# A change to a kernel

A Trainium2 kernel in Tile for eight cores. Each change is traced through the code before it is run; then its result is given, and at the end why.

## The inputs

From the reference program:

~~~python
kernel_name = 'mk_cond_seq_d2_seqx_r4_335717'
~~~

The reference program's inputs, by name, type and shape, before any split over the cores:

~~~text
x: bfloat16 [4, 512, 256]
cond_2048: bfloat16 [4, 512]
mask_BxSx1_fk1: bfloat16 [4, 512, 1]
mask_BxS_ff1: bfloat16 [4, 512]
L0_cond_ln_w: bfloat16 [256]
L0_cond_ln_b: bfloat16 [256]
L0_cond_Wq: bfloat16 [256, 256]
L0_cond_bq: bfloat16 [256]
L0_cond_Wk: bfloat16 [256, 256]
L0_cond_bk: bfloat16 [256]
L0_cond_Wv: bfloat16 [256, 256]
L0_cond_bv: bfloat16 [256]
L0_cond_W_emb: bfloat16 [512, 512]
L0_cond_b_emb: bfloat16 [512]
L0_cond_ln2_w: bfloat16 [256]
L0_cond_ln2_b: bfloat16 [256]
L0_cond_W_out: bfloat16 [256, 256]
L0_cond_b_out: bfloat16 [256]
L1_cond_norm_w: bfloat16 [256]
L1_cond_norm_b: bfloat16 [256]
L1_cond_q_w: bfloat16 [256, 256]
L1_cond_q_b: bfloat16 [256]
L1_cond_k_w: bfloat16 [256, 256]
L1_cond_k_b: bfloat16 [256]
L1_cond_v_w: bfloat16 [256, 256]
L1_cond_v_b: bfloat16 [256]
L1_cond_emb_w: bfloat16 [512, 512]
L1_cond_emb_b: bfloat16 [512]
L1_cond_sb_norm_w: bfloat16 [256]
L1_cond_sb_norm_b: bfloat16 [256]
L1_cond_out_w: bfloat16 [256, 256]
L1_cond_out_b: bfloat16 [256]
~~~

## The kernel

This version passes the check below.

~~~python
import concourse.bass as bass
from concourse import mybir
from concourse.libnrt import CoreAddress, get_dma_mask_from_physical
from concourse.replica_groups import logical_to_physical_core_id
BF = mybir.dt.bfloat16
F32 = mybir.dt.float32
ACTF = mybir.ActivationFunctionType
ALU = mybir.AluOpType
AX = mybir.AxisListType
PAIR = ("core_a", "core_b")
SHIFT = 40.0
RLO, RHI = 1e-30, 1e20
def input_shard_spec():
    return {
        "x": (PAIR, "hbm", None),
        "cond_2048": (PAIR, None),
        "mask_BxSx1_fk1": (PAIR, "hbm", None),
        "mask_BxS_ff1": (PAIR, "hbm"),
    }
def _phys(arm, rank):
    return logical_to_physical_core_id(arm.logical - arm.logical % 8 + rank, arm.node_id_4)
def _route(arm, rank):
    dst = _phys(arm, rank)
    a = CoreAddress.from_physical(dst)
    mask = get_dma_mask_from_physical(_phys(arm, arm.logical % 8), dst)
    return dict(pid=a.pnc, routing_id=a.rid, dma_engine_mask=mask)
def _to_rank0_total(arm):
    dst = _phys(arm, 0)
    return sum(bin(get_dma_mask_from_physical(_phys(arm, r), dst)).count("1") for r in range(8))
def kernel(tc, ins, outs):
    with tc.sbuf_pool(name="sb", bufs=1) as sb, tc.psum_pool(name="ps", bufs=1) as psp:
        _body(tc, ins, outs[0], sb, psp)
def _body(tc, ins, out, sb, psp):
    nc = tc.nc
    V, S, G, T = nc.vector, nc.scalar, nc.gpsimd, nc.tensor
    ET = mybir.EngineType
    count = [0]
    def sbt(shape, dt, name):
        return sb.tile(shape, dt, name=name, tag=name)
    def ps(bank, shape, dt=F32):
        count[0] += 1
        n = f"p{count[0]}"
        return psp.tile(shape, dt, name=n, tag=n, offset=bank * 2048)
    eb = sbt([128, 2, 4], F32, "eb")
    ap_ = sbt([128, 2, 128], BF, "ap")
    kp = sbt([128, 2, 2, 256], BF, "kp")
    ve = sbt([128, 4, 16, 17], BF, "ve")
    all0 = sbt([128, 8, 256], BF, "all0")
    all1 = sbt([128, 8, 256], BF, "all1")
    def col(name, n=2):
        t = sbt([128, n], BF, "c_" + name)
        nc.sync.dma_start(out=t[:], in_=ins[name].rearrange("(c p) -> p c", p=128))
        return t
    def row(name, n=256):
        t = sbt([128, n], BF, "r_" + name)
        nc.sync.dma_start(out=t[:], in_=ins[name].rearrange("(o n) -> o n", o=1).broadcast_to([128, n]))
        return t
    def wt(name, k=2, n=256):
        t = sbt([128, k, n], BF, "w_" + name)
        nc.sync.dma_start(out=t[:], in_=ins[name].rearrange("(c p) n -> p c n", p=128))
        return t
    x = sbt([128, 2, 256], BF, "x")
    nc.sync.dma_start(out=x[:], in_=ins["x"][0].rearrange("(t p) d -> p t d", p=128))
    lnw0 = col("L0_cond_ln_w")
    lnb0 = col("L0_cond_ln_b")
    cnd = sbt([128, 4], BF, "cnd")
    nc.sync.dma_start(out=cnd[:], in_=ins["cond_2048"][0].rearrange("(c p) -> p c", p=128))
    m0 = ins["mask_BxSx1_fk1"][0].rearrange("t o -> (t o)")
    mkb = sbt([128, 256], BF, "mkb")
    nc.sync.dma_start(out=mkb[:], in_=m0.rearrange("(o n) -> o n", o=1).broadcast_to([128, 256]))
    wk0 = wt("L0_cond_Wk")
    wq0 = wt("L0_cond_Wq")
    bq0 = row("L0_cond_bq")
    wv0 = wt("L0_cond_Wv")
    bv0 = row("L0_cond_bv")
    mkc0 = sbt([128, 2], BF, "mkc0")
    nc.sync.dma_start(out=mkc0[:], in_=m0.rearrange("(t p) -> p t", p=128))
    wemb0 = wt("L0_cond_W_emb", 4, 512)
    bemb0 = col("L0_cond_b_emb", 4)
    bout0 = row("L0_cond_b_out")
    ln2w0 = col("L0_cond_ln2_w")
    ln2b0 = col("L0_cond_ln2_b")
    wout0 = wt("L0_cond_W_out")
    lnw1 = col("L1_cond_norm_w")
    lnb1 = col("L1_cond_norm_b")
    wk1 = wt("L1_cond_k_w")
    wq1 = wt("L1_cond_q_w")
    qb1 = col("L1_cond_q_b")
    wv1 = wt("L1_cond_v_w")
    bv1 = row("L1_cond_v_b")
    mkc1 = sbt([128, 2], BF, "mkc1")
    nc.sync.dma_start(out=mkc1[:], in_=ins["mask_BxS_ff1"][0].rearrange("(t p) -> p t", p=128))
    ln2w1 = row("L1_cond_sb_norm_w")
    ln2b1 = row("L1_cond_sb_norm_b")
    bout1 = row("L1_cond_out_b")
    wemb1 = wt("L1_cond_emb_w", 4, 512)
    bemb1 = row("L1_cond_emb_b", 512)
    wout1 = wt("L1_cond_out_w")
    ident = sbt([128, 128], BF, "ident")
    G.memset(ident[:], 0.0)
    G.affine_select(out=ident[:], in_=ident[:], compare_op=ALU.not_equal, fill=1.0, base=0,
                    pattern=[[-1, 128]], channel_multiplier=1)
    zero = sbt([128, 512], BF, "zero")
    V.memset(zero[:], 0.0)
    ones = sbt([128, 128], BF, "ones")
    V.memset(ones[:], 1.0)
    mhalf = sbt([128, 1], F32, "mhalf")
    V.memset(mhalf[:], -0.5)
    bdm = sbt([128, 128], F32, "bdm")
    V.memset(bdm[:], 0.0)
    ind = sbt([128, 4], BF, "ind")
    V.memset(ind[:], 0.0)
    for j in range(4):
        V.memset(bdm[32 * j:32 * j + 32, 32 * j:32 * j + 32], 1.0)
        V.memset(ind[32 * j:32 * j + 32, j:j + 1], 1.0)
    par = sbt([128, 2], F32, "par")
    for i in range(2):
        V.tensor_reduce(par[:, i:i + 1], ident[:].rearrange("p (a b c) -> p a b c", a=4, b=2)[:, :, i, :],
                        AX.XY, ALU.add)
    cc_cm = tc.collective(replica_groups=[list(range(8))],
                          shared_outs=[eb[:, 1, :], ap_[:], kp[:, 1], ve[:, 2:4], all0[:], all1[:]], sems=7)
    cc = cc_cm.__enter__()
    def exchange(dst, src, sem):
        for arm in tc.SwitchCoreId([ET.Pool], n=128):
            cc.remote_dma(dst, src, remote_sem=cc.sems[sem], **_route(arm, (arm.logical % 8) ^ 1))
        cc.wait_inc(cc.sems[sem], 16, acquire=[dst])
    def warm(bank, k, n=512):
        d = ps(bank, [128, 512])
        for _ in range(k):
            T.matmul(d[:, 0:n], zero[:, 0:128], zero[:, 0:n], start=True, stop=True)
    def tof(eng, c, n, name):
        t = sbt([128, n], F32, name)
        if eng is S:
            S.copy(t[:], c)
        else:
            eng.tensor_copy(t[:], c)
        return t
    class Stats:
        def __init__(self, src, name, pr=slice(0, 128)):
            self.src, self.pr = src, pr
            self.st = sbt([128, 6], F32, name + "st")
            self.mv = sbt([128, 2], F32, name + "mv")
            self.rs = sbt([128, 1], F32, name + "rs")
        def bn(self):
            V.bn_stats(self.st[self.pr], self.src)
            return self
        def aggr(self):
            V.bn_aggr(self.mv[self.pr], self.st[self.pr])
            return self
        def rstd(self):
            V.tensor_scalar(self.mv[self.pr, 1:2], self.mv[self.pr, 1:2], 1e-5, None, ALU.add)
            G.tensor_tensor(self.rs[self.pr], self.mv[self.pr, 1:2], mhalf[self.pr], ALU.pow)
            return self
        def __getitem__(self, i):
            return (self.mv, self.rs)[i][self.pr]
    def stats(src, name):
        return Stats(src, name).bn().aggr().rstd()
    def norm(dst, src, ms):
        V.tensor_scalar(dst, src, ms[0][:, 0:1], ms[1], ALU.subtract, ALU.mult)
    with tc.manual_schedule(engines={ET.PE, ET.Activation, ET.DVE, ET.Pool}):
        warm(7, 9)
        lw0 = tof(S, lnw0[:], 2, "lw0")
        lb0 = tof(S, lnb0[:], 2, "lb0")
        cth = sbt([128, 4], F32, "cth")
        sc = sbt([128, 4], BF, "sc")
        scb = sbt([128, 4, 128], BF, "scb")
        S.activation(cth[:], cnd[:], ACTF.Tanh, scale=0.5)
        mbb = sbt([128, 256], F32, "mbb")
        S.activation(mbb[:], mkb[:], ACTF.Copy, bias=-1e6, scale=1e6)
        def ln_T(srcs, w, b, dst, nm, filler):
            h = sbt([128, 2, 256], BF, nm + "h")
            ms = [stats(srcs[t], f"{nm}{t}") for t in range(2)]
            p = [[ps(2 * t + d, [128, 128], BF) for d in range(2)] for t in range(2)]
            for t in range(2):
                norm(h[:, t, :], srcs[t], ms[t])
                for d in range(2):
                    T.transpose(p[t][d][:], h[:, t, d * 128:(d + 1) * 128], ident[:])
                filler(t)
            for t in range(2):
                tk = slice(t * 128, (t + 1) * 128)
                V.tensor_scalar(dst[:, 0, tk], p[t][0][:], w[:, 0:1], b[:, 0:1], ALU.mult, ALU.add)
                S.activation(dst[:, 1, tk], p[t][1][:], ACTF.Identity, bias=b[:, 1:2], scale=w[:, 1:2])
        x0 = sbt([128, 2, 256], BF, "x0")
        ln_T([x[:, 0, :], x[:, 1, :]], lw0, lb0, x0, "l0", lambda t: warm(7, 1))
        def proj_tok(p, w, xs, t, brow):
            T.matmul(p, ident[:], brow[:], start=True, stop=False)
            for d in range(2):
                T.matmul(p, xs[:, d, t * 128:(t + 1) * 128], w[:, d, :], start=False, stop=d == 1)
        G.tensor_scalar(cth[:], cth[:], 1.0, 0.5, ALU.add, ALU.mult)
        G.tensor_tensor(sc[:], cth[:], cnd[:], ALU.mult)
        mk0 = tof(G, mkc0[:], 2, "mk0")
        G.tensor_copy(scb[:], sc[:].unsqueeze(2).broadcast_to([128, 4, 128]))
        pkT = [ps(4 + c, [128, 256]) for c in range(2)]
        for t in range(2):
            for c in range(2):
                for d in range(2):
                    T.matmul(pkT[c][:, t * 128:(t + 1) * 128], wk0[:, d, c * 128:(c + 1) * 128],
                             x0[:, d, t * 128:(t + 1) * 128], start=d == 0, stop=d == 1)
        pq = [ps(6 + t, [128, 256]) for t in range(2)]
        pv = [ps(t, [128, 256]) for t in range(2)]
        for t in range(2):
            proj_tok(pq[t][:], wq0, x0, t, bq0)
        for t in range(2):
            proj_tok(pv[t][:], wv0, x0, t, bv0)
        kT = sbt([128, 2, 256], F32, "kT")
        kmx = sbt([128, 2], F32, "kmx")
        ekT = sbt([128, 2, 256], BF, "ekT")
        for c in range(2):
            V.tensor_tensor_reduce(kT[:, c, :], pkT[c][:], mbb[:], 1.0, -3e38, ALU.add, ALU.max, kmx[:, c:c + 1])
            V.tensor_scalar(eb[:, 0, c:c + 1], kmx[:, c:c + 1], -1.0, None, ALU.mult)
            S.activation(ekT[:, c, :], kT[:, c, :], ACTF.Exp, bias=eb[:, 0, c:c + 1], scale=1.0,
                         accum_out=eb[:, 0, 2 + c:3 + c])
        exchange(eb[:, 1, :], eb[:, 0, :], 0)
        qmx = sbt([128, 2, 8], F32, "qmx")
        qs = sbt([128, 2, 8, 32], F32, "qs")
        qe = sbt([128, 2, 256], BF, "qe")
        def qsub(t):
            pqt = pq[t][:].rearrange("p (h d) -> p h d", d=32)
            V.tensor_reduce(qmx[:, t, :], pqt, AX.X, ALU.max)
            V.tensor_tensor(qs[:, t], pqt, qmx[:, t, :].unsqueeze(2).broadcast_to([128, 8, 32]), ALU.subtract)
        pke = [ps(2 + c, [128, 2, 128], BF) for c in range(2)]
        ke = sbt([128, 2, 2, 128], BF, "ke")
        vv = sbt([128, 2, 256], BF, "vv")
        for c in range(2):
            for t in range(2):
                T.transpose(pke[c][:, t, :], ekT[:, c, t * 128:(t + 1) * 128], ident[:])
        qsub(0)
        S.activation(vv[:, 0, :], pv[0][:], ACTF.Copy, scale=mk0[:, 0:1])
        V.tensor_copy(ke[:, 0], pke[0][:])
        S.copy(ke[:, 1], pke[1][:])
        S.activation(vv[:, 1, :], pv[1][:], ACTF.Copy, scale=mk0[:, 1:2])
        qsub(1)
        pc0 = ps(5, [128, 4])
        pa = ps(4, [128, 2, 128])
        for g in range(2):
            for t in range(2):
                T.matmul(pa[:, g, :], ke[:, g, t, :], vv[:, t, g * 128:(g + 1) * 128], start=t == 0, stop=t == 1)
        for t in range(2):
            S.activation(qe[:, t, :], qs[:, t].rearrange("p h d -> p (h d)"), ACTF.Exp)
        ff = sbt([128, 2, 2], F32, "ff")
        tot = sbt([128, 2], F32, "tot")
        fs = sbt([128, 2, 2], F32, "fs")
        V.tensor_tensor(tot[:], eb[:, 0, 0:2], eb[:, 1, 0:2], ALU.min)
        V.tensor_tensor(ff[:], tot[:].unsqueeze(1).broadcast_to([128, 2, 2]), eb[:, :, 0:2], ALU.subtract)
        S.activation(ff[:], ff[:], ACTF.Exp)
        ao = sbt([128, 2, 128], BF, "ao")
        V.tensor_tensor(ao[:], pa[:], bdm[:].unsqueeze(1).broadcast_to([128, 2, 128]), ALU.mult)
        exchange(ap_[:], ao[:], 1)
        for j in range(4):
            for k in range(4):
                T.matmul(pc0[:, j:j + 1], wemb0[:, k, j * 128:(j + 1) * 128], sc[:, k:k + 1], start=k == 0, stop=k == 3)
        pqe = [ps(6 + g, [128, 256], BF) for g in range(2)]
        qeT = sbt([128, 2, 256], BF, "qeT")
        for g in range(2):
            for t in range(2):
                T.transpose(pqe[g][:, t * 128:(t + 1) * 128], qe[:, t, g * 128:(g + 1) * 128], ident[:])
        V.tensor_tensor(fs[:], ff[:], eb[:, :, 2:4], ALU.mult)
        V.tensor_tensor(tot[:], fs[:, 0, :], fs[:, 1, :], ALU.add)
        V.reciprocal(tot[:], tot[:])
        V.tensor_copy(qeT[:, 0, :], pqe[0][:])
        S.copy(qeT[:, 1, :], pqe[1][:])
        V.tensor_tensor(fs[:], ff[:], tot[:].unsqueeze(1).broadcast_to([128, 2, 2]), ALU.mult)
        pqs = ps(2, [128, 2, 2, 4])
        rq = sbt([128, 2, 2, 4], F32, "rq")
        for t in range(2):
            for g in range(2):
                T.matmul(pqs[:, t, g, :], qeT[:, g, t * 128:(t + 1) * 128], ind[:], start=True, stop=True)
        qT = sbt([128, 2, 2, 256], BF, "qT")
        for g in range(2):
            V.tensor_scalar(qT[:, 0, g, :], qeT[:, g, :], fs[:, 0, g:g + 1], None, ALU.mult)
        for g in range(2):
            V.tensor_scalar(qT[:, 1, g, :], qeT[:, g, :], fs[:, 1, g:g + 1], None, ALU.mult)
        V.reciprocal(rq[:], pqs[:])
        def cond_mm(p, wemb, bemb, ks):
            if 0 in ks:
                T.matmul(p[:], ident[:], bemb[:], start=True, stop=False)
            for k in ks:
                T.matmul(p[:], scb[:, k, :], wemb[:, k, :], start=False, stop=k == 3)
        def cond_ab(p, w2, b2, nm):
            e = sbt([128, 512], F32, nm + "e")
            A = sbt([128, 256], F32, nm + "A")
            B = sbt([128, 256], F32, nm + "B")
            V.tensor_scalar(e[:, 0:256], p[:, 0:256], 0.5, 0.5, ALU.mult, ALU.add)
            V.tensor_scalar(e[:, 256:512], p[:, 256:512], 0.5, None, ALU.mult)
            G.tensor_tensor(A[:], e[:, 0:256], w2[:], ALU.mult)
            G.tensor_tensor(B[:], e[:, 0:256], b2[:], ALU.mult)
            G.tensor_tensor(B[:], B[:], e[:, 256:512], ALU.add)
            return A, B
        e0 = sbt([128, 4], F32, "e0")
        A0 = sbt([128, 2], F32, "A0")
        B0 = sbt([128, 2], F32, "B0")
        V.tensor_tensor(e0[:], pc0[:], bemb0[:], ALU.add)
        G.tensor_scalar(A0[:], e0[:, 0:2], 1.0, None, ALU.add)
        G.tensor_tensor(B0[:], A0[:], ln2b0[:], ALU.mult)
        G.tensor_tensor(A0[:], A0[:], ln2w0[:], ALU.mult)
        G.tensor_tensor(B0[:], B0[:], e0[:, 2:4], ALU.add)
        py = [ps(t, [128, 2, 128]) for t in range(2)]
        for t in range(2):
            T.matmul(py[t][:].rearrange("p g l -> p (g l)"), zero[:, 0:128], zero[:, 0:256], start=True, stop=False,
                     skip_group_check=True)
        for t in range(2):
            for g in range(2):
                T.matmul(py[t][:, g, :], qT[:, 0, g, t * 128:(t + 1) * 128], ao[:, g, :], start=False, stop=False,
                         skip_group_check=True)
        for t in range(2):
            for g in range(2):
                T.matmul(py[t][:, g, :], qT[:, 1, g, t * 128:(t + 1) * 128], ap_[:, g, :], start=False, stop=True,
                         skip_group_check=True)
        class StyleU:
            def __init__(self, y, AB, nm, pr=slice(0, 128)):
                self.y, self.AB, self.pr = y, AB, pr
                self.ms = Stats(y, nm, pr)
                self.za = sbt([128, 256], F32, nm + "za")
                self.u = sbt([128, 256], BF, nm + "u")
            def center(self):
                V.scalar_tensor_tensor(self.za[self.pr], self.y, self.ms[0][:, 0:1], self.AB[0][self.pr],
                                       ALU.subtract, ALU.mult)
                return self
            def finish(self):
                V.scalar_tensor_tensor(self.u[self.pr], self.za[self.pr], self.ms[1], self.AB[1][self.pr],
                                       ALU.mult, ALU.add)
                return self.u
        def style_u(y, AB, nm):
            su = StyleU(y, AB, nm)
            su.ms.bn().aggr().rstd()
            return su.center()
        def style_tr(u, banks):
            pp = [ps(b, [128, 2, 128], BF) for b in banks]
            for p in pp:
                for d in range(2):
                    T.transpose(p[:, d, :], u[:, d * 128:(d + 1) * 128], ident[:])
            return pp
        def style_th(pp, nm):
            th = sbt([128, 2, 128], F32, nm + "t")
            S.activation(th[:], pp[0][:], ACTF.Tanh)
            return th
        def style_out(pp, th, wout, bank, nm):
            hT = sbt([128, 2, 128], BF, nm + "hT")
            V.scalar_tensor_tensor(hT[:], th[:], 1.0, pp[1][:], ALU.add, ALU.mult)
            po = ps(bank, [128, 256])
            for d in range(2):
                T.matmul(po[:], hT[:, d, :], wout[:, d, :], start=d == 0, stop=d == 1)
            return po
        def residual(dst, po, base):
            V.scalar_tensor_tensor(dst, po[:], 0.5, base, ALU.mult, ALU.add)
        x1 = sbt([128, 2, 256], F32, "x1")
        yn = sbt([128, 2, 256], F32, "yn")
        def y_norm(t):
            V.tensor_tensor(yn[:, t, :].rearrange("p (h l) -> p h l", h=8),
                            py[t][:].rearrange("p g (h l) -> p (g h) l", h=4),
                            rq[:, t].rearrange("p g h -> p (g h)").unsqueeze(2).broadcast_to([128, 8, 32]), ALU.mult)
        zn = sbt([128, 2, 256], BF, "zn")
        h0 = sbt([128, 2, 2, 128], BF, "h0")
        pz0 = [[ps(b, [128, 128], BF) for b in bs] for bs in ((2, 3), (5, 6))]
        def z_tr(t, ms):
            norm(zn[:, t, :], yn[:, t, :], ms)
            for d in range(2):
                T.transpose(pz0[t][d][:], zn[:, t, d * 128:(d + 1) * 128], ident[:])
        def z_out(t):
            for d in range(2):
                S.activation(h0[:, t, d, :], pz0[t][d][:], ACTF.Silu, bias=B0[:, d:d + 1], scale=A0[:, d:d + 1])
            for d in range(2):
                T.matmul(po0[t][:], h0[:, t, d, :], wout0[:, d, :], start=False, stop=d == 1)
        def o_pre(t):
            T.matmul(po0[t][:], ident[:], x[:, t, :], start=True, stop=False)
            T.matmul(po0[t][:], ident[:], bout0[:], start=False, stop=False)
        po0 = [ps(4, [128, 256])]
        o_pre(0)
        y_norm(0)
        ms0 = Stats(yn[:, 0, :], "s00").bn()
        y_norm(1)
        ms0.aggr().rstd()
        ms1 = Stats(yn[:, 1, :], "s01").bn().aggr().rstd()
        z_tr(0, ms0)
        po0.append(ps(0, [128, 256]))
        o_pre(1)
        z_tr(1, ms1)
        z_out(0)
        z_out(1)
        warm(1, 3)
        junk = sbt([128, 1], F32, "junk")
        S.activation(junk[:], mhalf[:], ACTF.Exp)
        lw1 = tof(G, lnw1[:], 2, "lw1")
        lb1 = tof(G, lnb1[:], 2, "lb1")
        mk1 = tof(G, mkc1[:], 2, "mk1")
        qbp = sbt([128, 2, 2], F32, "qbp")
        for c in range(2):
            for i in range(2):
                G.tensor_tensor(qbp[:, c, i:i + 1], qb1[:, c:c + 1], par[:, i:i + 1], ALU.mult)
        G.tensor_copy(ve[:, 0:2, :, 16], mkc1[:].unsqueeze(2).broadcast_to([128, 2, 16]))
        xo = sbt([128, 2, 256], BF, "xo")
        h1 = sbt([128, 2, 256], BF, "h1")
        pt = [[ps(b, [128, 128], BF) for b in bs] for bs in ((6, 7), (2, 5))]
        def l1_tr(t):
            for d in range(2):
                T.transpose(pt[t][d][:], h1[:, t, d * 128:(d + 1) * 128], ident[:])
        def l1_ev(t):
            tk = slice(t * 128, (t + 1) * 128)
            V.tensor_scalar(xo[:, 0, tk], pt[t][0][:], lw1[:, 0:1], lb1[:, 0:1], ALU.mult, ALU.add)
            S.activation(xo[:, 1, tk], pt[t][1][:], ACTF.Identity, bias=lb1[:, 1:2], scale=lw1[:, 1:2])
        m0_ = Stats(po0[0][:], "l10").bn().aggr().rstd()
        m1_ = Stats(po0[1][:], "l11").bn().aggr().rstd()
        norm(h1[:, 0, :], po0[0][:], m0_)
        S.copy(x1[:, 0, :], po0[0][:])
        l1_tr(0)
        l1_ev(0)
        norm(h1[:, 1, :], po0[1][:], m1_)
        qp = sbt([128, 2, 2, 256], BF, "qp")
        def proj(p, w, c, t):
            for d in range(2):
                T.matmul(p, w[:, d, c * 128:(c + 1) * 128], xo[:, d, t * 128:(t + 1) * 128], start=d == 0, stop=d == 1)
        def q_proj(bank, c, t):
            p = ps(bank, [128, 128])
            proj(p[:], wq1, c, t)
            return p
        def k_proj(bank, t):
            p = ps(bank, [128, 2, 128])
            for c in range(2):
                proj(p[:, c, :], wk1, c, t)
            return p
        def q_dve(p, c, i, t):
            V.tensor_scalar(qp[:, c, i, t * 128:(t + 1) * 128], p[:], par[:, i:i + 1], qbp[:, c, i:i + 1], ALU.mult,
                            ALU.add)
        def q_act(p, c, i, t):
            S.activation(qp[:, c, i, t * 128:(t + 1) * 128], p[:], ACTF.Identity, bias=qbp[:, c, i:i + 1],
                         scale=par[:, i:i + 1])
        def k_dve(p, t):
            V.tensor_copy(kp[:, 0, :, t * 128:(t + 1) * 128], p[:])
        pq1 = q_proj(1, 1, 0)
        pq0 = q_proj(4, 0, 0)
        pk0 = k_proj(3, 0)
        l1_tr(1)
        for i in range(2):
            q_act(pq1, 1, i, 0)
        for i in range(2):
            q_dve(pq0, 0, i, 0)
        k_dve(pk0, 0)
        l1_ev(1)
        S.copy(x1[:, 1, :], po0[1][:])
        fin = [sbt([128, 256], BF, f"fin{n}") for n in range(4)]
        chunks = [(0, 0, 128), (1, 0, 64), (1, 64, 64)]
        whole = lambda kh, c: [(0, kh, c, g, (0, 1)) for g in range(4)]
        half = lambda ch, kh, mts: [(ch, kh, c, g, mts) for g in range(4) for c in range(2)]
        both = (0, 1)
        units = (half(0, 0, (0,)) + half(0, 0, (1,)) + whole(1, 0) + whole(1, 1) + half(1, 0, both) +
                 half(1, 1, both) + half(2, 0, both) + half(2, 1, both))
        width = lambda u: 2 * len(u[4]) * chunks[u[0]][2]
        groups, cap, used = [[]], 3, 0
        for u in units:
            w = width(u)
            if used + w > 512 * cap:
                groups.append([])
                cap, used = 5 - cap, 0
            groups[-1].append((used, u))
            used += w
        last = len(groups) - 1
        done = [max(i for i, gr in enumerate(groups) if any(u[0] == ch for _, u in gr)) for ch in range(3)]
        yb = [ps(0, [128, 16, 17]), ps(1, [128, 8, 2, 17])]
        def qk(i):
            odd = i % 2
            n = max(o + width(u) for o, u in groups[i])
            p = ps(5 - 2 * odd, [128, 1536 - 512 * odd])
            P = sb.tile([128, 1536], BF, name=f"P{i}", tag="P", bufs=4)
            for k in range(2):
                for o, (ch, kh, c, g, mts) in groups[i]:
                    if k >= len(mts):
                        continue
                    mt = mts[k]
                    nt, t0, w = chunks[ch]
                    T.matmul(p[:, o + 2 * w * k:o + 2 * w * (k + 1)],
                             kp[32 * g:32 * g + 32, kh, c, mt * 128:(mt + 1) * 128],
                             qp[32 * g:32 * g + 32, c, :, nt * 128 + t0:nt * 128 + t0 + w], start=True, stop=True,
                             tile_position=(32 * g, 0))
            S.activation(P[:, 0:n], p[:, 0:n], ACTF.Exp, bias=-SHIFT)
            return P
        def av(i, P):
            for o, (ch, kh, c, g, mts) in groups[i]:
                for k, mt in enumerate(mts):
                    if ch == 0:
                        for j in range(2):
                            h = 8 * c + 2 * g + j
                            a = o + 256 * k + 128 * j
                            T.matmul(yb[0][:, h, :], P[:, a:a + 128], ve[:, 2 * kh + mt, h, :], start=False,
                                     stop=kh == 1 and mt == 1, skip_group_check=True)
                    else:
                        h = 8 * c + 2 * g
                        a = o + 128 * k
                        T.matmul(yb[ch][:, h // 2], P[:, a:a + 128], ve[:, 2 * kh + mt, h:h + 2, :], start=False,
                                 stop=kh == 1 and mt == 1, skip_group_check=True)
        def yzero(ch):
            T.matmul(yb[ch][:].rearrange("p h l -> p (h l)" if ch == 0 else "p h j l -> p (h j l)"), zero[:, 0:128], zero[:, 0:272], start=True, stop=False,
                     skip_group_check=True)
        xb1 = sbt([128, 2, 256], F32, "xb1")
        xhl = sbt([128, 2, 2, 256], BF, "xhl")
        y1 = sbt([128, 2, 256], F32, "y1")
        ry = sbt([128, 32], F32, "ry")
        okt = sbt([128, 36], F32, "okt")
        okr = sbt([128, 2], F32, "okr")
        cl = sbt([128, 32], F32, "cl")
        flag = [sbt([1, 1], mybir.dt.int32, f"flag{n}") for n in range(2)]
        rc = [slice(16, 32), slice(0, 8), slice(8, 16)]
        def part(ch):
            nt, t0, w = chunks[ch]
            return nt, slice(t0, t0 + w)
        def range_clip(cs):
            V.tensor_scalar(cl[:, cs], ry[:, cs], RLO, RHI, ALU.max, ALU.min)
        def range_eq(cs):
            V.tensor_tensor(okt[:, cs], cl[:, cs], ry[:, cs], ALU.is_equal)
        def mask_sq():
            mm = sbt([128, 4], F32, "mm")
            V.tensor_tensor(mm[:], ve[:, :, 0, 16], ve[:, :, 0, 16], ALU.mult)
            return mm
        def mask_eq(mm):
            V.tensor_tensor(okt[:, 32:36], mm[:], ve[:, :, 0, 16], ALU.is_equal)
        def range_min():
            V.tensor_reduce(okr[:, 0:1], okt[:, 16:36], AX.X, ALU.min)
        def flag_mm(n, bank):
            pf = ps(bank, [1, 1])
            for i in range(n):
                T.matmul(pf[:], okr[:, i:i + 1], mhalf[:], start=i == 0, stop=i == n - 1)
            return pf
        def set_flag(n, pf):
            V.tensor_scalar(flag[n][:], pf[:], -64.0 * (n + 1) + 0.25, None, ALU.is_gt)
        def slow_path():
            mb = sbt([128, 4], F32, "mb")
            mh = sbt([128, 2, 4], BF, "mh")
            V.tensor_scalar(mb[:], ve[:, :, 0, 16], 1.0, 1e6, ALU.subtract, ALU.mult)
            V.tensor_copy(mh[:, 0], mb[:])
            V.tensor_tensor(mh[:, 1], mb[:], mh[:, 0], ALU.subtract)
            dg = sbt([128, 2, 4, 128], BF, "dg")
            pm = ps(7, [128, 512])
            for i in range(2):
                V.tensor_tensor(dg[:, i], ident[:].unsqueeze(1).broadcast_to([128, 4, 128]),
                                mh[:, i].unsqueeze(2).broadcast_to([128, 4, 128]), ALU.mult)
                T.matmul(pm[:], ones[:], dg[:, i].rearrange("p m n -> p (m n)"), start=i == 0, stop=i == 1)
            mbs = sbt([128, 512], F32, "mbs")
            V.tensor_copy(mbs[:], pm[:])
            mx = sbt([128, 2, 16], F32, "mx")
            for h in range(16):
                c, g, j = h // 8, h // 2 % 4, h % 2
                for nt in range(2):
                    pS = ps(2 + nt, [128, 512])
                    T.matmul(pS[:], qp[32 * g:32 * g + 32, c, j, nt * 128:(nt + 1) * 128],
                             kp[32 * g:32 * g + 32, :, c, :], start=True, stop=True, tile_position=(32 * g, 0))
                    sS = sb.tile([128, 512], F32, name=f"sS{h}{nt}", tag="sS", bufs=2)
                    V.tensor_tensor_reduce(sS[:], pS[:], mbs[:], 1.0, -3e38, ALU.add, ALU.max, mx[:, nt, h:h + 1])
            V.tensor_scalar(mx[:], mx[:], -1.0, None, ALU.mult)
            mxs = sbt([128, 2, 4, 2, 16], BF, "mxs")
            for b in range(4):
                V.tensor_copy(mxs[:, :, b, 0], mx[:])
                V.tensor_tensor(mxs[:, :, b, 1], mx[:], mxs[:, :, b, 0], ALU.subtract)
            pmt = ps(4, [128, 2, 128], BF)
            for nt in range(2):
                T.transpose(pmt[:, nt, :], mxs[:, nt].rearrange("p b i h -> p (b i h)"), ident[:])
            mT = sbt([128, 256], BF, "mT")
            V.tensor_copy(mT[:], pmt[:].rearrange("p t n -> p (t n)"))
            sel = sbt([128, 16], F32, "sel")
            V.tensor_reduce(sel[:], ident[:].rearrange("p (b h) -> p h b", b=8), AX.X, ALU.add)
            mr = sbt([128, 16, 256], BF, "mr")
            V.tensor_tensor(mr[:], mT[:].unsqueeze(1).broadcast_to([128, 16, 256]),
                            sel[:].unsqueeze(2).broadcast_to([128, 16, 256]), ALU.mult)
            vp = sbt([128, 4, 16, 32], BF, "vp")
            V.memset(vp[:], 0.0)
            V.memset(vp[:, :, :, 16], 1.0)
            V.tensor_copy(vp[:, :, :, 0:16], ve[:, :, :, 0:16])
            yT = sbt([128, 4, 256], BF, "yT")
            pyt = [ps(nt, [128, 4, 4, 32], BF) for nt in range(2)]
            for p in range(8):
                c, g, k = p // 4, p % 4, p % 2
                if k == 0:
                    pY = ps(5 + p // 2 % 2, [128, 512])
                for m in range(4):
                    kh, mt = m // 2, m % 2
                    pT = ps(2 + m % 2, [128, 512])
                    T.matmul(pT[:], kp[32 * g:32 * g + 32, kh, c, mt * 128:(mt + 1) * 128],
                             qp[32 * g:32 * g + 32, c, :, :].rearrange("p j n -> p (j n)"), start=True, stop=False,
                             tile_position=(32 * g, 0))
                    T.matmul(pT[:], ones[32 * g:32 * g + 32, :],
                             mr[32 * g:32 * g + 32, 2 * p:2 * p + 2, :].rearrange("p j n -> p (j n)"),
                             start=False, stop=True, tile_position=(32 * g, 0))
                    pe = sb.tile([128, 512], BF, name=f"pe{p}{m}", tag="pe", bufs=2)
                    S.activation(pe[:], pT[:], ACTF.Exp, bias=mb[:, m:m + 1])
                    T.matmul(pY[64 * k:64 * k + 64, :], vp[:, m, 2 * p:2 * p + 2, :].rearrange("p j l -> p (j l)"), pe[:],
                             start=m == 0, stop=m == 3, tile_position=(0, 64 * k))
                for j in range(2):
                    pr = slice(64 * k + 32 * j, 64 * k + 32 * j + 32)
                    V.tensor_copy(yT[pr, p // 2, :], pY[pr, 256 * j:256 * j + 256])
                if k == 1:
                    for nt in range(2):
                        T.transpose(pyt[nt][:, p // 2].rearrange("p k l -> p (k l)"),
                                    yT[:, p // 2, nt * 128:(nt + 1) * 128], ident[:])
            for nt in range(2):
                yn_ = pyt[nt][:].rearrange("p q k l -> p (q k) l")
                rs = sbt([128, 16], F32, f"slr{nt}")
                V.reciprocal(rs[:], yn_[:, :, 16])
                V.tensor_tensor(y1[:, nt, :].rearrange("p (h l) -> p h l", h=16), yn_[:, :, 0:16],
                                rs[:].unsqueeze(2).broadcast_to([128, 16, 16]), ALU.mult)
                us = style_u(y1[:, nt, :], AB1, f"sl{nt}").finish()
                pp = style_tr(us, (7,)) * 2
                th = style_th(pp, f"sl{nt}")
                po = style_out(pp, th, wout1, 2, f"sl{nt}")
                V.tensor_tensor(fin[2 + nt][:], po[:], xb1[:, nt, :], ALU.add)
        def y_A():
            V.reciprocal(ry[:, rc[0]], yb[0][:, :, 16])
            V.tensor_tensor(y1[:, 0, :].rearrange("p (h l) -> p h l", h=16), yb[0][:, :, 0:16],
                            ry[:, rc[0]].unsqueeze(2).broadcast_to([128, 16, 16]), ALU.mult)
            return StyleU(y1[:, 0, :], AB1, "s10")
        def y_recip(ch):
            for j in range(2):
                V.reciprocal(ry[64 * j:64 * j + 64, rc[ch]], yb[ch][64 * j:64 * j + 64, :, j, 16])
            return sbt([128, 8, 16], BF, f"yp{ch}")
        def y_half(ch, yp, j):
            pj = slice(64 * j, 64 * j + 64)
            V.tensor_tensor(yp[pj], yb[ch][pj, :, j, 0:16],
                            ry[pj, rc[ch]].unsqueeze(2).broadcast_to([64, 8, 16]), ALU.mult)
        def unfold(ch, yp, bank):
            nt, pr = part(ch)
            yu = ps(bank, [128, 8, 2, 16])
            for j in range(2):
                T.matmul(yu[pr, :, j, :], ident[:, 64 * j:64 * j + 64], yp[:], start=True, stop=True,
                         tile_position=(0, pr.start))
            return StyleU(yu[pr].rearrange("p h j l -> p (h j l)"), AB1, f"s1{ch}", pr)
        def u_tr(ch, u, bank):
            nt, pr = part(ch)
            w = pr.stop - pr.start
            pz = ps(bank, [128, 2, w], BF)
            for d in range(2):
                T.transpose(pz[:, d, :], u[pr, d * 128:(d + 1) * 128], ident[pr, pr])
            return pz
        def w_pre(ch, bank):
            nt, pr = part(ch)
            po = ps(bank, [128, 256])
            for i in range(2):
                T.matmul(po[pr], ident[:, pr], xhl[:, i, nt, :], start=i == 0, stop=False, tile_position=(0, pr.start))
            return po
        def w_out(ch, po, hT):
            nt, pr = part(ch)
            for d in range(2):
                T.matmul(po[pr], hT[:, d, :], wout1[:, d, :], start=False, stop=d == 1, tile_position=(0, pr.start))
        def silu_u(ch, pz):
            nt, pr = part(ch)
            hT = sbt([128, 2, pr.stop - pr.start], BF, f"hT{ch}")
            S.activation(hT[:], pz[:], ACTF.Silu, scale=2.0)
            return hT
        def send(chs, cond, off=0):
            for arm in tc.SwitchCoreId([ET.Pool], n=128):
                with tc.If(cond):
                    cc.rebase()
                    for ch in chs:
                        nt, pr = part(ch)
                        cc.remote_dma((all0, all1)[nt][pr, arm.logical % 8, :], fin[nt + off][pr],
                                      remote_sem=cc.sems[4 + ch], **_route(arm, 0))
        def settle(ch):
            nt, pr = part(ch)
            for arm in tc.SwitchCoreId([ET.Pool], n=128):
                if arm.logical % 8 == 0:
                    cc.wait_inc(cc.sems[4 + ch], _to_rank0_total(arm), acquire=[(all0, all1)[nt][pr]])
        Ps = {0: qk(0)}
        pk1 = k_proj(4, 1)
        k_dve(pk1, 1)
        exchange(kp[:, 1], kp[:, 0], 2)
        Ps[1] = qk(1)
        pvb = ps(0, [128, 2, 256])
        pv1 = [pvb[:, t, :] for t in range(2)]
        proj_tok(pv1[0], wv1, xo, 0, bv1)
        proj_tok(pv1[1], wv1, xo, 1, bv1)
        pqt = [q_proj(1 + c, c, 1) for c in range(2)]
        for t in range(2):
            V.tensor_scalar(ve[:, t, :, 0:16], pv1[t].rearrange("p (h l) -> p h l", h=16), mk1[:, t:t + 1], None,
                            ALU.mult)
        for c in range(2):
            for i in range(2):
                q_dve(pqt[c], c, i, 1)
        exchange(ve[:, 2:4], ve[:, 0:2], 3)
        dA, dB, dC = done
        for i in range(last + 1):
            while len(Ps) + i < min(last + 1, i + (4 if i < 4 else 3)):
                Ps[len(Ps) + i] = qk(len(Ps) + i)
            if i == 0:
                for ch in range(2):
                    yzero(ch)
                pc1 = ps(2, [128, 512])
            if i in (1, 2):
                cond_mm(pc1, wemb1, bemb1, (2 * i - 2, 2 * i - 1))
            if i == 3:
                AB1 = cond_ab(pc1, ln2w1, ln2b1, "e1")
            if i == 6:
                yb.append(ps(2, [128, 8, 2, 17]))
                yzero(2)
            if i == dB:
                pzA = u_tr(0, uA, 0)
            if i == dB + 1:
                suB = unfold(1, ypB, 1)
            av(i, Ps.pop(i))
            if i == 2:
                for t in range(2):
                    G.tensor_tensor(xb1[:, t, :], x1[:, t, :], bout1[:], ALU.add)
                G.tensor_copy(xhl[:, 0], xb1[:])
                G.tensor_tensor(xhl[:, 1], xb1[:], xhl[:, 0], ALU.subtract)
            if i == dA:
                suA = y_A()
                suA.ms.bn().aggr().rstd()
                suA.center()
                range_clip(rc[0])
                mm = mask_sq()
                uA = suA.finish()
                mask_eq(mm)
                range_eq(rc[0])
                range_min()
            if i == dB:
                ypB = y_recip(1)
                y_half(1, ypB, 0)
                y_half(1, ypB, 1)
            if i == dB + 1:
                pf0 = flag_mm(1, 4)
                suB.ms.bn()
                set_flag(0, pf0)
                flA = nc.values_load(flag[0][:], engines=[ET.Pool], min_val=0, max_val=1)
                poA = w_pre(0, 3)
                suB.ms.aggr().rstd()
                suB.center()
        thA = style_th([pzA], "s10")
        S.activation(junk[:], mhalf[:], ACTF.Silu)
        hA = sbt([128, 2, 128], BF, "hA")
        V.scalar_tensor_tensor(hA[:], thA[:], 1.0, pzA[:], ALU.add, ALU.mult)
        warm(5, 1)
        w_out(0, poA, hA)
        S.copy(fin[0][:], poA[:])
        send([0], flA == 0)
        ypC = y_recip(2)
        y_half(2, ypC, 0)
        y_half(2, ypC, 1)
        suC = unfold(2, ypC, 7)
        bc = slice(0, 16)
        range_clip(bc)
        uB = suB.finish()
        range_eq(bc)
        suC.ms.bn()
        V.tensor_reduce(okr[:, 1:2], okt[:, bc], AX.X, ALU.min)
        poB = w_pre(1, 4)
        pzB = u_tr(1, uB, 5)
        pf1 = flag_mm(2, 1)
        warm(0, 1)
        suC.ms.aggr().rstd()
        set_flag(1, pf1)
        fl1 = nc.values_load(flag[1][:], engines=[ET.Pool], min_val=0, max_val=1)
        hB = silu_u(1, pzB)
        poC = w_pre(2, 6)
        w_out(1, poB, hB)
        suC.center()
        S.copy(fin[1][0:64], poB[0:64])
        uC = suC.finish()
        pzC = u_tr(2, uC, 0)
        hC = silu_u(2, pzC)
        w_out(2, poC, hC)
        V.tensor_copy(fin[1][64:128], poC[64:128])
        send([1, 2], fl1 == 0)
        fl = nc.values_load(flag[1][:], engines=[ET.PE, ET.Activation, ET.DVE, ET.Pool], min_val=0, max_val=1)
        with tc.If(fl == 1):
            slow_path()
        send([0], flA == 1, 2)
        settle(0)
        send([1, 2], fl == 1, 2)
        settle(1)
        settle(2)
    cc_cm.__exit__(None, None, None)
    ov = out.rearrange("b (h t p) d -> t p (b h) d", h=2, t=2)
    pid = nc.sync.partition_id()
    with tc.If(pid == 0):
        nc.sync.dma_start(out=ov[0], in_=all0[:])
        for a in (0, 64):
            nc.sync.dma_start(out=ov[1][a:a + 64], in_=all1[a:a + 64])
~~~

## The check

Each version is built for the chip and then run in the instruction-level simulator with its race detector on. The run must end, and the outputs must be finite and agree with the reference within bounds. A version can fail by a data race, a semaphore race, a deadlock, NaN or inf, wrong values, a read of memory that it has not written, or a refusal by the build. The simulator fills memory that was never written with NaN and refuses most reads of bytes that still belong to an earlier tile. Tile gives a tile its slot at its first write; tiles of one tag take their slots in the order in which the code first writes them, while other ready work may be reordered; a deadlock over slots is found when the kernel is built. The race detector takes semaphore waits and drains, with what follows from them, as order. Queue order serves between TensorE's matmuls and transposes, except in the row-tile case below; on another engine it does not order a compute instruction's write after an earlier compute instruction's read, whatever the distance. It also counts as data races, when nothing orders them, two engines on one PSUM bank and 32-partition quadrant, reads included; two matmuls from different row tiles of one tiling mode into one bank and quadrant; and two Pool instructions in which different Q7 cores both read or both write the same 16 partitions, the cores being counted from each operand's start partition. A wait on an engine's compute instruction covers its earlier compute instructions. Most reads of SBUF or PSUM bytes last written under another tensor's name are refused, padding included.

## Change 1, to the kernel above

~~~diff
--- before.py
+++ after.py
@@ -401,9 +401,9 @@
         m0_ = Stats(po0[0][:], "l10").bn().aggr().rstd()
         m1_ = Stats(po0[1][:], "l11").bn().aggr().rstd()
         norm(h1[:, 0, :], po0[0][:], m0_)
-        S.copy(x1[:, 0, :], po0[0][:])
         l1_tr(0)
         l1_ev(0)
+        S.copy(x1[:, 0, :], po0[0][:])
         norm(h1[:, 1, :], po0[1][:], m1_)
         qp = sbt([128, 2, 2, 256], BF, "qp")
         def proj(p, w, c, t):
@@ -427,8 +427,8 @@
         def k_dve(p, t):
             V.tensor_copy(kp[:, 0, :, t * 128:(t + 1) * 128], p[:])
         pq1 = q_proj(1, 1, 0)
-        pq0 = q_proj(4, 0, 0)
-        pk0 = k_proj(3, 0)
+        pq0 = q_proj(3, 0, 0)
+        pk0 = k_proj(4, 0)
         l1_tr(1)
         for i in range(2):
             q_act(pq1, 1, i, 0)
@@ -663,6 +663,7 @@
         pvb = ps(0, [128, 2, 256])
         pv1 = [pvb[:, t, :] for t in range(2)]
         proj_tok(pv1[0], wv1, xo, 0, bv1)
+        Ps[2] = qk(2)
         proj_tok(pv1[1], wv1, xo, 1, bv1)
         pqt = [q_proj(1 + c, c, 1) for c in range(2)]
         for t in range(2):
~~~

### Trace

1. The diff, hunk by hunk.
 - Hunk 1: `S.copy(x1[:, 0, :], po0[0][:])` moves behind `l1_tr(0)` and `l1_ev(0)`; it reads bank 4 and writes x1 half 0.
 - Hunk 2: `pq0` goes from bank 4 to 3, and `pk0` from 3 to 4.
 - Hunk 3: `Ps[2] = qk(2)` is issued between the two `proj_tok` calls into `pvb` (bank 0). It touches banks 5 to 7, tag "P" (bufs=4), kp and qp.

2. Hunk 1: can the copy meet another engine on bank 4? DVE reads po0[0] in `bn` and in `norm(h1[:, 0, :], ...)`. ACT now runs `l1_ev(0)` first, which reads pt[0][1], a transpose of h1[:, 0], which that norm wrote. The chain DVE norm, PE transpose, ACT evacuation, ACT copy orders the two bank-4 readers, and both name the tensor po0[0], so the generated waits also cover them. The next DVE read is `norm(h1[:, 1, :], po0[1][:])`, in bank 0. The Trainium skill's PSUM page makes bank and quadrant the unit of collision; banks 0 and 4 differ.

3. Does a reader of x1[:, 0] run too early? Its first use is `G.tensor_tensor(xb1[:, t, :], x1[:, t, :], ...)` at i == 2, after the copy in the code. The dependency remains, under the same name.

4. Hunk 2: who held banks 3 and 4? Bank 3 last held pz0[0][1] (pz0[0] uses banks 2 and 3), read by ACT in `z_out(0)`. That read precedes `pq0 = q_proj(3, 0, 0)` in the code, so the new tile waits for its release. Bank 4 held po0[0]; its last access is the moved copy, still ahead of `pk0 = k_proj(4, 0)`. That copy needs only transposes issued before pq1, so PE's wait for it closes no cycle.

5. Who takes those banks next? `q_dve(pq0, 0, i, 0)` reads bank 3 and `k_dve(pk0, 0)` bank 4. Then `pk1 = k_proj(4, 1)` follows the pk0 read, which already gates `qk(0)` through kp. `qk(1)` takes `ps(3, [128, 1024])`, banks 3 and 4, after pq0's two reads and pk1's read. Shapes are at most 256 fp32, 1 KiB in one bank.

6. Hunk 3: what does group 2 hold? The caps alternate 1536, 1024, 1536. The first sixteen units are 256 wide: group 0 takes six, group 1 four, group 2 the last six. Group 2 is therefore units 2 to 7 of `half(0, 0, (1,))`: ch 0, kh 0, mt 1, g 1 to 3, c 0 and 1.

7. Are its operands written? It reads kp[:, 0, c, 128:256], written by `k_dve(pk1, 1)` above, and qp columns 0 to 127, written by `q_act`/`q_dve` with t = 0. It does not read kp[:, 1], which the peer fills, nor the t = 1 half of qp, which comes later. Nothing is unwritten.

8. Do its row tiles collide? Offsets 0, 256, ..., 1280 put g 1 in bank 5, g 2 in bank 6, g 3 in bank 7, two units each: one row tile per bank. Group 0 used g 0, 1, 2 in those banks, but the ACT Exp of group 0 must read and release its tile first, which orders the two sets.

9. Does it break the pvb accumulation? `proj_tok(pv1[0], ...)` ends with stop at d == 1 before qk(2). The later start=True for pv1[1] clears bits in bank 0, not data, and no further matmul adds to pv1[0]. qk(2) never writes bank 0. The DVE reads of pvb stay behind both projections, and bank-level tracking covers that tensor.

10. Slots and the loop: P0, P1, P2 occupy three of four slots. At i = 0, len(Ps) = 3, so `while 3 < 4` issues only qk(3), the fourth slot; then av(0) and pop(0). At i = 1 the keys are 1, 2, 3 and qk(4) takes P0's slot after av(0). At the last trips the bound `last + 1` uses the same count and no group is issued twice.

11. Could qk(2) hang PE? It waits for ACT's Exp of group 0, which waits only for qk(0) earlier on PE. ACT's Exp of group 2 follows that of group 1. Neither needs pv1[1], pqt or an exchange, and semaphores 2 and 3 keep their order on Pool.

12. Forecast: the riskiest new access is pk0's write over po0[0] in bank 4, closed by the release after the moved `S.copy`, which precedes it in code. No fault was found; a pass is expected.

Verdict before the run: it passes the check (chance of passing: 94 in 100).

### Result

The version passed the check.

## Why change 1 passed

A near version deadlocked:

~~~text
concourse.bass_interp.DeadlockException: Deadlock detected!
Tile p35_741 (needed by I-742, InstMatmult from kernel.py::410) is waiting for a slot of tag 'p35' (without tag= or offset=, a tile's tag is its name) of pool 'ps' (bufs=1); live tiles on the bytes of that tag's free slots: p27_657.
If tiles on the same bytes must be live at the same time, give one of them other bytes, for example with offset= or a larger ring window.
Core 0, ins I-743, InstMatmult from kernel.py::410 deadlocked waiting for instruction I-742, InstMatmult from kernel.py::410 to start in instruction I-743
[cut]
~~~

From that version to this one:

~~~diff
--- before.py
+++ after.py
@@ -404,4 +404,5 @@
         l1_tr(0)
         l1_ev(0)
+        S.copy(x1[:, 0, :], po0[0][:])
         norm(h1[:, 1, :], po0[1][:], m1_)
         qp = sbt([128, 2, 2, 256], BF, "qp")
@@ -427,6 +428,6 @@
             V.tensor_copy(kp[:, 0, :, t * 128:(t + 1) * 128], p[:])
         pq1 = q_proj(1, 1, 0)
-        pq0 = q_proj(4, 0, 0)
-        pk0 = k_proj(3, 0)
+        pq0 = q_proj(3, 0, 0)
+        pk0 = k_proj(4, 0)
         l1_tr(1)
         for i in range(2):
@@ -436,6 +437,5 @@
         k_dve(pk0, 0)
         l1_ev(1)
-        for t in range(2):
-            S.copy(x1[:, t, :], po0[t][:])
+        S.copy(x1[:, 1, :], po0[1][:])
         fin = [sbt([128, 256], BF, f"fin{n}") for n in range(4)]
         chunks = [(0, 0, 128), (1, 0, 64), (1, 64, 64)]
~~~

The rule comes from the message: p35 waits for a slot while p27 is live on the same bytes. Counting the `ps` calls makes p27 `po0[0]` and p35 `pq0`, both on bank 4 in the near version.

There, both x1 copies stand in a loop after `l1_ev(1)`. `pq0` on PE needs `po0[0]` released, and that release needs the copy. On ACT the copy stands behind `l1_ev(1)`, which reads the transposes of `l1_tr(1)`. PE issues those after `pq0`, and engine order here is the code's (`tc.manual_schedule`). The cycle closes on itself.

In this version `S.copy(x1[:, 0, :], po0[0][:])` stands right after `l1_ev(0)`. It needs only `l1_tr(0)`, which PE issues before `pq1`, so bank 4 is freed before `pk0 = k_proj(4, 0)`. The copy of half 1 may stay late, since it holds bank 0, which is next taken by `pvb`, after `l1_tr(1)`.

The bank swap alone would likely only move the stall from `pq0` to `pk0`, which also precedes `l1_tr(1)` (not run). In the kernel before the change the copy stood still earlier, ahead of `l1_tr(0)`, and protected `pq0` on bank 4.

The early `qk(2)` has its operands written, banks 5 to 7 released by the Exp of group 0, and a free slot among the four of tag "P".

On a chip. No chip run of this version is shown, and a pass in the simulator leaves that open.

The trace in hindsight. Step 4 decided it: "needs only transposes issued before pq1, so PE's wait for it closes no cycle" is the property that the near version lacks. Recounting groups of 6, 4 and 6 units, offsets 0 to 1280, the while bounds at i = 0 and 1, and the bank holders in steps 4 and 5 gives the same numbers. 

The pass settles the doubts on the bank 4 handover, on `qk(2)` between the two projections into `pvb`, and on the fourth slot of "P". No step rested on left-out lines.

To carry over. When a PSUM evacuation moves later under a fixed engine order, find the next tile on its bank and check that the evacuation does not stand behind work which needs matmuls or transposes issued after that tile's first write.
